# A change to a kernel

A Trainium2 kernel in raw Bass. Each change is traced through the code before it is run; then its result is given, and at the end why.

## The inputs

From the reference program:

~~~python
kernel_name = 'mk_gps_d1_gnn_r8_e74e28'
~~~

The reference program's inputs, by name, type and shape:

~~~text
x: float32 [6250, 256]
src: int32 [106250]
dst: int32 [106250]
edge_attr_16: float32 [106250, 16]
L0_gnn_W1: float32 [256, 256]
L0_gnn_b1: float32 [256]
L0_gnn_W2: float32 [256, 256]
L0_gnn_b2: float32 [256]
L0_gnn_eps: float32 [1]
L0_mix_wq: float32 [256, 256]
L0_mix_bq: float32 [256]
L0_mix_wk: float32 [256, 256]
L0_mix_bk: float32 [256]
L0_mix_wv: float32 [256, 256]
L0_mix_bv: float32 [256]
L0_mix_wo: float32 [256, 256]
L0_mix_bo: float32 [256]
L0_ffn_router_w: float32 [8, 256]
L0_ffn_w1: float32 [8, 256, 256]
L0_ffn_b1: float32 [8, 256]
L0_ffn_w2: float32 [8, 256, 256]
L0_ffn_b2: float32 [8, 256]
~~~

## The kernel

This version passes the check below. Parts that the changes do not touch are left out, as marked.

~~~python
from contextlib import ExitStack
import concourse.bass as bass
from concourse import mybir
F32 = mybir.dt.float32
F32R = mybir.dt.float32r
F16 = mybir.dt.float16
I32 = mybir.dt.int32
U32 = mybir.dt.uint32
ALU = mybir.AluOpType
ACT = mybir.ActivationFunctionType
AX_X = mybir.AxisListType.X
P = 128
D = 256
KH = D // P
N = 6250
NE = 8
HD = 32
TILES = -(-N // P)
LAST_ROWS = N - (TILES - 1) * P
SUPER = 2
STEPS = -(-TILES // SUPER)
E = 106250
J = 18
SEG = J * P
MAX_EXTRA = -(-E // SEG) - 1
# ... lines 26 to 28 left out
TABLE_SCALE = 2048.0
LN_EPS = 1e-5
NORM_EPS = 1e-6
LB = 8
LBATCHES = (TILES - 1) // LB
# ... lines 34 to 40 left out
        self.sem, self.per = sem, per
    def wait(self, eng, step, k):
        value = step * self.per + k
        if isinstance(value, int) and value <= 0:
            return
        eng.wait_ge(self.sem, value)
class Chain:
    def __init__(self, sem, per):
        self.sem, self.per, self.step, self.k = sem, per, 0, 0
    def begin(self, step):
        self.step, self.k = step, 0
# ... lines 52 to 54 left out
    def wait(self, eng):
        eng.wait_ge(self.sem, self.step * self.per + self.k)
def rows_of(tile):
    return LAST_ROWS if isinstance(tile, int) and tile == TILES - 1 else P
def tiles_of(step):
    return TILES - SUPER * step if isinstance(step, int) and step == STEPS - 1 else SUPER
def gps_layer(nc, x_d, src_d, dst_d, w, out_d):
    with ExitStack() as ctx:
        def sb(name, shape, dt=F32):
            return ctx.enter_context(nc.sbuf_tensor(name, shape, dt))
        def sem(name):
            return ctx.enter_context(nc.semaphore(name))
        xn_d = nc.dram_tensor("xn_scratch", [N, D], F32).ap()
        table_d = nc.dram_tensor("table_scratch", [N, 2 * D], F16).ap()
        ctl_d = nc.dram_tensor("control_scratch", [TILES, 2], I32).ap()
        rest_d = nc.dram_tensor("rest_scratch", [TILES * P, D], F32).ap()
# ... lines 71 to 74 left out
        kvwo = sb("kvwo", [P, 2, KH, D], F32R)
# ... lines 76 to 78 left out
        wo = sb("wo", [P, KH, D])
        stage_w = sb("stage_w", [P, 2, 2 * KH, D])
# ... lines 81 to 86 left out
        bg1 = sb("bg1", [P, KH])
# ... lines 88 to 93 stand in the diff
        dst_stage = sb("dst_stage", [P, 2, J], I32)
# ... lines 95 to 98 left out
        ident = sb("ident", [P, P])
        headmask = sb("headmask", [P, P])
        ones = sb("ones", [P, P])
        control = sb("control", [1, TILES, 2], I32)
        most = sb("most", [1, 1], I32)
        area = sb("area", [P, 7168])
        lx = area[:, 0:4096].rearrange("p (b t c) -> p b t c", b=2, t=LB)
        tokT = sb("tokT", [P, 2, 2, KH, 2 * P], F32R)
        lxn = [v.rearrange("p (t c) -> p t c", t=LB) for v in
               (area[:, 4096:6144], onehot[:, :, :, :].rearrange("p u j c -> p (u j c)")[:, 0:2 * LB * D].bitcast(F32))]
        def two(n, k=512):
# ... lines 110 to 118 stand in the diff
        kb = two(512).rearrange("p (u c) -> p u c", u=2)
        kr = two(1024).rearrange("p (u c) -> p u c", u=2)
        kf = two(1536).rearrange("p (u c) -> p u c", u=2)
        kvm = two(2048, KH * P).rearrange("p (k c) -> p k c", k=KH)
        kvmT = two(2304, KH * P).rearrange("p (k c) -> p k c", k=KH)
# ... lines 124 to 139 left out
        lnm = sb("lnm", [P, 2, LB])
# ... lines 141 to 147 stand in the diff
        hT = sb("hT", [P, 2, KH, 2 * P], F32R)
# ... lines 149 to 166 left out
        prec = sb("prec", [P, SUPER])
        wtop = sb("wtop", [P, SUPER, 2])
# ... lines 169 to 181 stand in the diff
        s_row = [sem("chunk_rows0"), sem("chunk_rows1")]
# ... lines 183 to 189 left out
        s_kf, s_kva, s_kv1 = sem("k_features"), sem("kv_accumulated"), sem("v_ones")
        s_kvx, s_kvy = sem("kvwo_vector"), sem("kvwo_tensor")
        s_kvz = sem("kvwo_scalar")
# ... lines 193 to 196 left out
        s_table = sem("table_complete")
        s_xidx, s_xdst, s_xbase = sem("rest_indices"), sem("rest_dst"), sem("rest_loaded")
        s_xhot, s_xsum, s_xadd, s_xout = sem("rest_onehot"), sem("rest_summed"), sem("rest_added"), sem("rest_stored")
        s_xchain = sem("rest_chain")
        s_xgath = [sem(f"rest_gathered{j}") for j in range(J)]
        s_wrs = sem("router_weights_split")
        s_gate = sem("gate_passed")
        def count(name, per):
            return Count(sem(name), per)
# ... lines 206 to 218 stand in the diff
        c_ln, c_tok, c_acc = count("ln2_scales", 1), count("tokens_normed", 1), count("acc_started", 1)
        c_tk, c_khi, c_klo = count("tokT_in_psum", 1), count("tokT_hi", 1), count("tokT_lo", 1)
# ... lines 221 to 226 left out
        def rows(s):
            return P if tiles_of(s) == SUPER else LAST_ROWS
        def super_rows(dram, s):
            if tiles_of(s) == 1:
                return dram[s * SUPER * P:N, :]
            return dram[bass.ds(s * (SUPER * P), SUPER * P), :].rearrange("(t p) c -> p t c", p=P)
        def super_buf(buf, s):
            return buf[0:LAST_ROWS, 0, :] if tiles_of(s) == 1 else buf
        def cut(buf, s):
            return buf[0:rows(s), 0:tiles_of(s)]
        def tokens(buf, s):
# ... lines 238 to 277 stand in the diff
            with eng.Fori(1, TILES // 2) as r:
# ... lines 279 to 287 left out
        weights = [([w["wk"], w["wv"]], "kv"), ([w["wq"], w["wg1"]], "q1"), ([w["wg2"]], "g2")]
        weights += [([w["we1"][e], w["we2"][e]], e) for e in range(NE)]
        PIECES = [0]
        for sources, _ in weights:
            PIECES.append(PIECES[-1] + len(sources))
        def parts(n, part):
            key = weights[n][1]
            if key == "kv":
                dst = [wkv[:, part, :, 0:D], wkv[:, part, :, D:2 * D]]
            elif key == "q1":
                dst = [wq[:, part], wg1[:, part]]
            elif key == "g2":
                dst = [wg2[:, part]]
# ... lines 301 to 306 stand in the diff
        @block.sync
        def _(sp):
# ... lines 309 to 312 left out
            def load_x(b):
                if b >= 2:
                    sp.wait_ge(s_lxn, b - 1)
                to = lx[:, b % 2] if b < LBATCHES else lx[0:LAST_ROWS, b % 2, 0, :]
                sp.dma_start(to, batch(x_d, b)).then_inc(s_lx[b % 2], 16)
# ... lines 318 to 326 stand in the diff
            sp.dma_start(d_cur, dst_d[0:P * CHUNKS].rearrange("(p c) -> p c", p=P)).then_inc(s_dst, 16)
            sp.dma_start(d_next, dst_d[1:P * CHUNKS + 1].rearrange("(p c) -> p c", p=P)).then_inc(s_dst, 16)
            sp.dma_start(d_last, w["last_dst"].broadcast_to([TILES, CHUNKS])).then_inc(s_dst, 16)
            load_w(1)
            sp.dma_start(wo[:, :, :], w["wo"].rearrange("(k p) n -> p k n", p=P)).then_inc(s_wo, 16)
            for b in range(LBATCHES + 1):
# ... lines 333 to 338 left out
                sp.wait_ge(s_llo, b + 1)
# ... lines 340 to 347 stand in the diff
                    sp.wait_ge(s_ctlo, 16)
# ... lines 349 to 351 left out
            sp.sem_inc(s_table, 1)
            sp.wait_ge(s_most, 1)
# ... lines 354 to 359 left out
            with sp.If(extra > 0):
                with sp.Fori(0, TILES) as tile:
                    sp.dma_start(rest_d[bass.ds(tile * P, P), :], bout2[:, :]).then_inc(s_xout, 16)
                    sp.wait_ge(s_xout, 16)
                    sp.sem_clear(s_xout)
                with sp.Fori(0, extra) as k:
                    with sp.Fori(0, TILES) as tile:
# ... lines 367 to 376 stand in the diff
                start = start_of(tile)
                if not (isinstance(r, int) and r == 0):
# ... lines 379 to 386 left out
        def _(pool):
# ... lines 388 to 405 left out
            for b in range(P // HD):
# ... lines 407 to 413 stand in the diff
                if n == 1:
# ... lines 415 to 447 left out
        def _(act):
            act.dma_start(bkv[:, 0, :], w["bk"].broadcast_to([P, D])).then_inc(s_bias, 16)
            act.dma_start(bkv[:, 1, :], w["bv"].broadcast_to([P, D])).then_inc(s_bias, 16)
            act.dma_start(bout[:, :], w["bg2"].broadcast_to([P, D])).then_inc(s_bias, 16)
            act.dma_start(bout2[:, :], w["bo"].broadcast_to([P, D])).then_inc(s_bias, 16)
            act.dma_start(bq[:, :], w["bq"]).then_inc(s_bias, 16)
            act.dma_start(bg1[:, :], w["bg1"]).then_inc(s_bias, 16)
            act.dma_start(be1[:, :, :], w["be1"]).then_inc(s_bias, 16)
# ... lines 456 to 461 stand in the diff
                act.wait_ge(s_lrs, b + 1)
                if b >= 2:
                    act.wait_ge(s_lout[b % 2], 32 * (b // 2))
                for t in range(nt):
                    last = act.activation(lxn[b % 2][0:r, t, :], lx[0:r, b % 2, t, :], ACT.Identity,
                                          bias=lnm[0:r, b % 2, t:t + 1], scale=lrs[0:r, b % 2, t:t + 1])
                last.then_inc(s_lxn, 1)
# ... lines 469 to 478 stand in the diff
                wait_tile(act, s_mt, j - 1)
                src = xn_d[j * P:j * P + rows_of(j), :] if isinstance(j, int) else xn_d[bass.ds(j * P, P), :]
                act.dma_start(mxn[0:rows_of(j), u, :], src).then_inc(s_mxn[u], 16)
            def split_mix(j, u):
                r = rows_of(j)
                act.wait_ge(s_mt, j + 1)
                wait_tile(act, s_kvp, j - 1)
                act.activation(mxT[:, u, 0, :, 0:r], halves(ps_mt[u])[:, :, 0:r], ACT.Copy).then_inc(s_mhi, 1)
            def mix_tile(j, u):
# ... lines 488 to 493 left out
                wait_tile(act, s_kf, j - 1)
# ... lines 495 to 515 stand in the diff
                    for half in range(KH):
                        last = act.activation(tokens(gact[:, i % 2], s)[:, half], tokens(halves(ps_l1[i % 2]), s)[:, half],
# ... lines 518 to 525 left out
                elif key == "combT":
                    c_ct.wait(act, s, 1)
                    n = SUPER * P if tiles_of(s) == SUPER else LAST_ROWS
                    act.activation(combT[:, 0:n], ps_g[2][0:NE, 0:n], ACT.Copy).then_inc(c_ctc.sem, 1)
                elif key == "trans":
                    c_x1.wait(act, s, 0)
                    act.dma_start(super_buf(xs, s), super_rows(x_d, s)).then_inc(c_xs.sem, 16)
                    c_tx.wait(act, s, 1)
                    c_q.wait(act, s, 0)
# ... lines 535 to 544 stand in the diff
                    last.then_inc(c_qneg.sem, 1)
                    c_qneg.wait(act, s, 1)
                    act.activation(tokens(ex, s), tokens(ex, s), ACT.Exp, scale=-1.0).then_inc(c_qexp.sem, 1)
                elif key == "gin1":
                    c_w1.wait(act, s, 1)
                    c_rlo.wait(act, s, 0)
                    for half in range(KH):
                        last = act.activation(tokens(rT, s)[:, half], tokens(halves(ps_g[0]), s)[:, half], ACT.Relu,
                                              bias=bg1[:, half:half + 1])
                    last.then_inc(c_r.sem, 1)
# ... lines 555 to 573 stand in the diff
                    for t in range(tiles_of(s)):
                        last = act.activation(tok[0:rows(s), t, :], acc[0:rows(s), v, t, :], ACT.Identity,
                                              bias=gnm[0:rows(s), t:t + 1], scale=gy[0:rows(s), t:t + 1])
# ... lines 577 to 579 left out
                    act.activation(tokens(tokT[:, v, 0], s), tokens(halves(ps_g[0]), s), ACT.Copy).then_inc(c_khi.sem, 1)
                elif key == "router":
                    c_top.wait(act, s, 1)
                    for t in range(tiles_of(s)):
# ... lines 584 to 589 stand in the diff
            act.dma_start(super_rows(out_d, last), super_buf(acc[:, last % 2], last)).then_inc(c_out.sem, 16)
            act.wait_ge(c_out.sem, 16 * STEPS)
        @block.tensor
        def _(pe):
            pe.wait_ge(s_const, 9 + P // HD)
# ... lines 595 to 613 left out
            def transposes_mix(j, u):
                r = rows_of(j)
                if isinstance(j, int):
                    pe.wait_ge(s_mxn[u], 16 * (j // 2 + 1))
                else:
                    pe.wait_ge(s_mxn[u], j * 8 + (16 - 8 * u))
                wait_tile(pe, s_mlo, j - 1)
                for k in range(KH):
                    last = pe.transpose(halves(ps_mt[u])[:, k, 0:r], mxn[0:r, u, k * P:(k + 1) * P], ident[0:r, 0:r])
                last.then_inc(s_mt, 1)
# ... lines 624 to 635 left out
            def accumulate_mix(j, u):
                r = rows_of(j)
                pe.wait_ge(s_kf, j + 1)
                pe.wait_ge(s_kb, 2 * j + 2)
                for k in range(KH):
                    last = pe.matmul(ps_kva[k][:, 0:P + 1], kf[0:r, u, k * P:(k + 1) * P], vf[0:r, u, k, 0:P + 1],
                                     start=isinstance(j, int) and j == 0, stop=isinstance(j, int) and j == TILES - 1,
                                     skip_group_check=True)
                last.then_inc(s_kva, 1)
            def mix_tile(j, u):
                if not beyond(j + 1):
                    transposes_mix(j + 1, 1 - u)
# ... lines 648 to 669 stand in the diff
# ... lines 670 to 687 left out
            def transposes(bank_, src, s):
                r = rows(s)
                for t in range(tiles_of(s)):
                    for k in range(KH):
                        last = pe.transpose(halves(bank_)[:, k, t * P:t * P + r], src[0:r, t, k * P:(k + 1) * P],
                                            ident[0:r, 0:r])
                return last
            def stage(key, s, i, v):
# ... lines 696 to 721 left out
                elif key == "trans":
                    c_xn2.wait(pe, s, 16)
                    c_khi.wait(pe, s, 0)
                    c_klo.wait(pe, s, 0)
# ... lines 726 to 732 stand in the diff
                    c_accb.wait(pe, s, 0)
                    product_T(ps_g[2], wq, xT, s).then_inc(c_q.sem, 1)
                elif key == "gin1":
                    c_hhi.wait(pe, s, 1)
                    c_hlo.wait(pe, s, 1)
# ... lines 738 to 747 stand in the diff
# ... lines 748 to 752 left out
                elif key == "tokT":
                    c_tok.wait(pe, s, 1)
                    c_r.wait(pe, s, 1)
                    transposes(ps_g[0], tok, s).then_inc(c_tk.sem, 1)
# ... lines 757 to 763 stand in the diff
                        for wp, ap in PASSES:
                            for k in range(KH):
                                last = pe.matmul(ps_g[1][0:r, t * NE:(t + 1) * NE], tokT[:, v, ap, k, t * P:t * P + r],
                                                 wr[:, wp, k, :], start=n == 0, stop=n == len(PASSES) * KH - 1,
                                                 skip_group_check=True)
                                n += 1
                    last.then_inc(c_lg.sem, 1)
                elif key == "agg" and i < tiles_of(s):
                    c_h.wait(pe, s, i)
# ... lines 773 to 778 stand in the diff
# ... lines 779 to 790 left out
            def small_values():
                dve.wait_ge(s_bias, 160)
                dve.tensor_tensor(bout[:, :], bout[:, :], bout2[:, :], ALU.add).then_inc(s_bprep, 1)
                dve.wait_ge(s_bprep, 1)
# ... lines 795 to 801 stand in the diff
# ... lines 802 to 880 left out
            dve.wait_ge(s_wrs, 1)
            dve.tensor_tensor(wr[:, 1], wr_f[:, :, :], wr[:, 0].bitcast(F32), ALU.subtract).then_inc(s_wrs, 1)
            def relative(u, tile):
                return dve.tensor_scalar(dst_rel[:, u, :], dst_stage[:, u, :],
                                         tile_base[:, tile:tile + 1] if isinstance(tile, int) else tile_base[:, bass.ds(tile, 1)],
                                         None, ALU.subtract)
# ... lines 887 to 895 stand in the diff
                    with dve.Fori(0, TILES) as tile:
                        dve.wait_ge(s_xdst, 16)
                        dve.sem_clear(s_xdst)
                        relative(0, tile).then_inc(s_xchain, 1)
                        dve.wait_ge(s_xchain, 1)
                        onehots(0).then_inc(s_xhot, 1)
                        dve.wait_ge(s_xsum, 1)
# ... lines 903 to 912 stand in the diff
                dve.tensor_tensor(mxT[:, u, 1, :, 0:r], halves(ps_mt[u])[:, :, 0:r], mxT[:, u, 0, :, 0:r].bitcast(F32),
                                  ALU.subtract).then_inc(s_mlo, 1)
            def mix_tile(j, u):
# ... lines 916 to 919 left out
                wait_tile(dve, s_kva, j - 1)
                dve.tensor_tensor(kb[0:r, u, :], ps_kvp[u][0:r, 0:D], bkv[0:r, 0, :], ALU.add).then_inc(s_kb, 1)
                dve.tensor_tensor(vf[0:r, u, :, 0:P], halves(ps_kvp[u])[0:r, 1, :].rearrange("p (k c) -> p k c", k=KH),
                                  bkv[0:r, 1, :].rearrange("p (k c) -> p k c", k=KH), ALU.add).then_inc(s_kb, 1)
# ... lines 924 to 943 stand in the diff
            def lo_part(parts_, whole, s):
                return dve.tensor_tensor(tokens(parts_[:, 1], s), tokens(whole, s), tokens(parts_[:, 0], s).bitcast(F32), ALU.subtract)
            def stage(key, s, i, v):
                r, nt = rows(s), tiles_of(s)
                if key == "hot" and i < nt:
# ... lines 949 to 952 left out
# ... lines 953 to 971 stand in the diff
                elif key == "l2":
# ... lines 973 to 979 left out
                elif key == "bias2":
                    c_b2.wait(dve, s, 1)
                    c_acc.wait(dve, s, 1)
                    dve.tensor_tensor(cut(acc[:, v], s), cut(halves(ps_g[2]), s), cut(acc[:, v], s), ALU.add).then_inc(c_accb.sem, 1)
                elif key == "trans":
# ... lines 985 to 991 stand in the diff
                        last = dve.scalar_tensor_tensor(out=tokens(qf, s)[:, half], in0=tokens(halves(ps_g[2]), s)[:, half],
                                                        scalar=bq1[:, half:half + 1], in1=tokens(ex, s)[:, half],
                                                        op0=ALU.add, op1=ALU.max)
                    last.then_inc(c_qf.sem, 1)
                elif key == "gin1":
# ... lines 997 to 1007 stand in the diff
# ... lines 1008 to 1010 left out
                    dve.tensor_tensor(cut(xs, s), cut(xs, s), bout[0:r, :].rearrange("p (o c) -> p o c", o=1).broadcast_to([r, nt, D]),
                                      ALU.add).then_inc(c_xb.sem, 1)
# ... lines 1013 to 1035 left out
                elif key == "router":
# ... lines 1037 to 1066 left out
                    for n, pick in enumerate((pick0, pick1)):
                        inc(dve.tensor_tensor(pick[0:r, 0:nt, :], pick[0:r, 0:nt, :],
                                              wtop[0:r, 0:nt, n:n + 1].broadcast_to([r, nt, NE]), ALU.mult))
                    wait()
# ... lines 1071 to 1076 stand in the diff
           L0_ffn_w2, L0_ffn_b2):
# ... lines 1078 to 1104 left out
~~~

## The check

Each version is built for the chip and then run in the instruction-level simulator with its race detector on. The run must end, and the outputs must be finite and agree with the reference within bounds. A version can fail by a data race, a semaphore race, a deadlock, NaN or inf, wrong values, a read of memory that it has not written, or a refusal by the build. The simulator fills memory that was never written with NaN and refuses most reads of bytes that still belong to an earlier tile.

## Change 1, to the kernel above

~~~diff
--- before.py
+++ after.py
@@ -88,6 +88,7 @@
         be1 = sb("be1", [P, NE, KH])
         be2 = sb("be2", [NE, D])
         eps1 = sb("eps1", [P, 1])
+        own_scale = sb("own_scale", [P, 1])
         ring = sb("ring", [P, 2, J, 2 * D], F16)
         onehot = sb("onehot", [P, 2, J, P], F16)
         idx_stage = sb("idx_stage", [P, 2, J], I32)
@@ -110,9 +111,9 @@
             return area[:, n:n + k]
         def view(n):
             return two(n).rearrange("p (t c) -> p t c", t=2)
-        xs, xn2, xe, h = view(0), view(512), view(1024), view(1536)
-        rT, ex, qf, nrm = view(2048), view(2560), view(3072), view(3584)
-        qs, tok = view(4096), view(4608)
+        rT, ex, qf, tok, qs = view(0), view(512), view(1024), view(1536), view(2048)
+        h = [view(2560), view(3072)]
+        xa, xn2, xs = view(3584), view(4096), view(4608)
         acc = two(5120, 1024).rearrange("p (u t c) -> p u t c", u=2, t=2)
         gact = two(6144, 1024).rearrange("p (u t c) -> p u t c", u=2, t=2)
         mxn = two(0).rearrange("p (u c) -> p u c", u=2)
@@ -141,7 +142,7 @@
         cs = sb("cs", [P, 16])
         ctl_i = sb("ctl_i", [P, 2], I32)
         row_i = sb("row_i", [P, 2], I32)
-        ksm = sb("ksm", [P, KH, P])
+        ksm = sb("ksm", [P, KH, P // HD])
         ksum = sb("ksum", [P, KH])
         xT = sb("xT", [P, 2, KH, 2 * P], F32R)
         mxT = xT[:, :, :, :].rearrange("p a k c -> p (a k c)").rearrange("p (u a k c) -> p u a k c", u=2, a=2, k=KH)
@@ -169,13 +170,15 @@
         pick0 = sb("pick0", [P, SUPER, NE])
         pick1 = sb("pick1", [P, SUPER, NE])
         wr_f = sb("wr_f", [P, KH, NE])
+        n8 = sb("n8", [P, SUPER, KH, P // HD])
+        rn8 = sb("rn8", [P, SUPER, KH, P // HD])
         comb = sb("comb", [P, 2, SUPER, NE])
         combT = sb("combT", [NE, 2 * P])
         bank = [ctx.enter_context(nc.psum_tensor(f"bank{i}", [P, 512], F32)) for i in range(8)]
         ps_l1, ps_l2, ps_agg, ps_g = bank[0:2], bank[2:4], bank[4], bank[5:8]
         ps_kvp, ps_kva, ps_mt = bank[0:2], bank[2:4], bank[5:7]
         s_bias, s_wload, s_wo = sem("bias_loaded"), [sem("weights_loaded0"), sem("weights_loaded1")], sem("wo_loaded")
-        s_whi, s_wlo = sem("weight_hi"), sem("weight_lo")
+        s_whi, s_wlo, s_wlo2 = sem("weight_hi"), sem("weight_lo"), sem("weight_lo_late")
         s_const, s_bprep = sem("constants"), sem("biases_prepared")
         s_dst, s_ctlchain, s_viol = sem("dst_loaded"), sem("control_chain"), sem("violations_summed")
         s_ctlo, s_ctl, s_most = sem("control_stored"), sem("control_loaded"), sem("control_complete")
@@ -206,13 +209,14 @@
         c_rel, c_hot = count("dst_relative", 2), count("onehot_ready", 2)
         c_rest, c_xr = count("rest_reloaded", 16), count("rest_joined", 1)
         c_xs, c_xn2 = count("x_loaded", 16), count("xn_loaded", 16)
-        c_xe, c_agg, c_h = count("xn_scaled", 1), count("segment_summed", 2), count("h_ready", 2)
+        c_xa, c_agg, c_h = count("own_xn_loaded", 16), count("segment_summed", 2), count("h_ready", 2)
         c_hp = count("h_first_part", 2)
         c_tx, c_th = count("xT_in_psum", 1), count("hT_in_psum", 1)
         c_xhi, c_xlo = count("xT_hi", 1), count("xT_lo", 1)
         c_hhi, c_hlo = count("hT_hi", 1), count("hT_lo", 1)
         c_q, c_qneg, c_qexp, c_qf = count("q_product", 1), count("q_negative", 1), count("q_exp", 1), count("q_features", 1)
         c_w1, c_r, c_rhi, c_rlo = count("gin1_product", 1), count("gin1_relu", 1), count("gin1_hi", 1), count("gin1_lo", 1)
+        c_nx, c_nt = count("reciprocals_spread", 1), count("reciprocals_transposed", 1)
         c_n, c_ne, c_nr, c_qs = count("norm_product", 1), count("norm_eps", 1), count("norm_reciprocal", 1), count("q_normed", 1)
         c_qhi, c_qlo = count("q_hi", 1), count("q_lo", 1)
         c_o, c_xb, c_x1 = count("layer_product", 1), count("x_plus_bias", 1), count("residual1", 1)
@@ -238,40 +242,60 @@
             return buf[:, :, 0:(SUPER * P if tiles_of(s) == SUPER else LAST_ROWS)]
         def halves(b):
             return b[:, :].rearrange("p (t c) -> p t c", t=2)
-        ORDER = ["hot 0", "l1 0", "combT", "l1 1", "store", "bias2", "trans", "loadxn", "l1 2", "l2 0",
-                 "q", "l1 3", "l2 1", "gin1", "l1 4", "l2 2", "norm", "hot 1", "agg 0", "l1 5", "l2 3",
+        ORDER = ["hot 0", "l1 0", "combT", "l1 1", "store", "bias2", "trans", "loadxn", "loadxa", "l1 2", "l2 0",
+                 "q", "l1 3", "l2 1", "gin1", "l1 4", "l2 2", "norm", "hot 1", "agg 0", "l1 5", "l2 3", "norm2",
                  "out", "l1 6", "l2 4", "agg 1", "l1 7", "l2 5", "tokT", "l2 6", "router", "l2 7"]
-        STAGE = {"hot": "a", "agg": "a", "loadxn": "a", "l1": "m", "l2": "m", "combT": "m", "bias2": "m",
-                 "store": "m", "trans": "g", "q": "g", "gin1": "g", "norm": "g", "out": "g", "tokT": "g",
-                 "router": "g"}
+        STAGE = {"hot": "a", "agg": "a", "loadxa": "a", "l1": "m", "l2": "m", "combT": "m", "bias2": "m",
+                 "store": "m", "loadxn": "p", "trans": "g", "q": "g", "gin1": "g", "norm": "g", "norm2": "g",
+                 "out": "g", "tokT": "g", "router": "g"}
+        AHEAD = {"a": 2, "p": 1, "g": 0, "m": -1}
         LOOP_FROM = 2
-        TURNS = (STEPS - 1 - 2 - LOOP_FROM) // 2
+        TURNS = (STEPS - 1 - AHEAD["a"] - LOOP_FROM) // 2
         def main_program(eng, stage_fn):
-            def step(a, g, m, u):
+            def step(n, u):
                 for name in ORDER:
                     key, *arg = name.split()
-                    s = {"a": a, "g": g, "m": m}[STAGE[key]]
-                    if s is not None:
-                        stage_fn(key, s, int(arg[0]) if arg else None, 1 - u if STAGE[key] == "g" else u)
-            def alone(n):
-                step(*(n - k if 0 <= n - k < STEPS else None for k in range(3)), n % 2)
-            for n in range(LOOP_FROM + 2):
-                alone(n)
+                    ahead = AHEAD[STAGE[key]]
+                    s = n + ahead
+                    if not (isinstance(n, int) and not 0 <= s < STEPS):
+                        stage_fn(key, s, int(arg[0]) if arg else None, (u + ahead) % 2)
+            for n in range(LOOP_FROM):
+                step(n, n % 2)
             with eng.Fori(0, TURNS) as turn:
                 for b in range(2):
-                    step(*(turn * 2 + (LOOP_FROM + b + k) for k in (2, 1, 0)), b)
-            for n in range(LOOP_FROM + 2 + 2 * TURNS, STEPS + 2):
-                alone(n)
+                    step(turn * 2 + (LOOP_FROM + b), b)
+            for n in range(LOOP_FROM + 2 * TURNS, STEPS + 1):
+                step(n, n % 2)
+        EARLY_W = 7
+        BESIDE = {1: ("w", EARLY_W), 3: ("w", EARLY_W + 1), 5: ("w", EARLY_W + 2), 7: ("w", EARLY_W + 3),
+                  11: ("a", 0, 0), 21: ("a", 0, 1), 31: ("a", 1, 0), 41: ("a", 1, 1)}
         MIX_AHEAD = 3
-        MIX_TURNS = (TILES - 1 - MIX_AHEAD) // 2
-        def mix_program(eng, tile_fn):
-            tile_fn(0, 0)
-            tile_fn(1, 1)
-            with eng.Fori(1, MIX_TURNS) as turn:
-                tile_fn(turn * 2, 0)
-                tile_fn(turn * 2 + 1, 1)
-            for j in range(2 * MIX_TURNS, TILES):
-                tile_fn(j, j % 2)
+        MIX_LOOP = 8
+        def mix_program(eng, tile_fn, weight_fn, stage_fn):
+            def hook(j):
+                if j in BESIDE:
+                    kind, *arg = BESIDE[j]
+                    if kind == "w":
+                        weight_fn(*arg)
+                    else:
+                        s, i = arg
+                        if i == 0:
+                            stage_fn("loadxa", s, None, s % 2)
+                        stage_fn("hot", s, i, s % 2)
+                        stage_fn("agg", s, i, s % 2)
+            end = (TILES - 1 - MIX_AHEAD) // 2 * 2
+            j = 0
+            while j < TILES:
+                stop = min([t + 1 for t in BESIDE if t >= j] + [end])
+                if MIX_LOOP <= j < end and stop - j >= 4:
+                    with eng.Fori(j // 2, stop // 2) as turn:
+                        tile_fn(turn * 2, 0)
+                        tile_fn(turn * 2 + 1, 1)
+                    j = stop
+                else:
+                    tile_fn(j, j % 2)
+                    j += 1
+                hook(j - 1)
         def pair_program(eng, tile_fn):
             for u in range(2):
                 tile_fn(u, 0, u)
@@ -301,6 +325,9 @@
             else:
                 dst = [we1[:, part, key], we2[:, part, key]]
             return [(d, stage_w[:, n % 2, i * KH:(i + 1) * KH, :]) for i, d in enumerate(dst)]
+        def staged(n):
+            return [(source.rearrange("(k p) n -> p k n", p=P), stage_w[:, n % 2, i * KH:(i + 1) * KH, :])
+                    for i, source in enumerate(weights[n][0])]
         def loaded_pieces(n):
             return sum(PIECES[i + 1] - PIECES[i] for i in range(n % 2, n + 1, 2))
         block = ctx.enter_context(nc.Block())
@@ -318,9 +345,8 @@
             def load_w(n):
                 if n >= 2:
                     sp.wait_ge(s_wlo, PIECES[n - 1])
-                for i, source in enumerate(weights[n][0]):
-                    sp.dma_start(stage_w[:, n % 2, i * KH:(i + 1) * KH, :],
-                                 source.rearrange("(k p) n -> p k n", p=P)).then_inc(s_wload[n % 2], 16)
+                for source, to in staged(n):
+                    sp.dma_start(to, source).then_inc(s_wload[n % 2], 16)
             load_x(0)
             load_w(0)
             load_x(1)
@@ -340,8 +366,7 @@
                 rows16 = ltab[0:LAST_ROWS, b % 2, 0].rearrange("p h c -> p (h c)") if last else \
                     ltab[:, b % 2].rearrange("p t h c -> p t (h c)")
                 sp.dma_start(batch(table_d, b), rows16).then_inc(s_lout[b % 2], 16)
-                for n in range(2 * b + 2, min(2 * b + 4, len(weights))):
-                    load_w(n)
+                load_w(b + 2)
                 if b == 3:
                     sp.wait_ge(s_ctlchain, CTL_CHAIN)
                     sp.dma_start(ctl_d, ctl_i[0:TILES, :]).then_inc(s_ctlo, 16)
@@ -367,10 +392,10 @@
                         start = start_of(tile)
                         sp.dma_start(idx_stage[:, 0, :], segment(src_d, start + (k * SEG + SEG))).then_inc(s_xidx, 16)
                         sp.dma_start(dst_stage[:, 0, :], segment(dst_d, start + (k * SEG + SEG))).then_inc(s_xdst, 16)
-                        sp.dma_start(xe[:, 0, :], rest_d[bass.ds(tile * P, P), :]).then_inc(s_xbase, 16)
+                        sp.dma_start(xa[:, 0, :], rest_d[bass.ds(tile * P, P), :]).then_inc(s_xbase, 16)
                         sp.wait_ge(s_xadd, 1)
                         sp.sem_clear(s_xadd)
-                        sp.dma_start(rest_d[bass.ds(tile * P, P), :], xe[:, 0, :]).then_inc(s_xout, 16)
+                        sp.dma_start(rest_d[bass.ds(tile * P, P), :], xa[:, 0, :]).then_inc(s_xout, 16)
                         sp.wait_ge(s_xout, 16)
                         sp.sem_clear(s_xout)
             def indices(tile, r, u):
@@ -407,7 +432,7 @@
                 pool.wait_ge(s_const, 9 + b)
                 pool.memset(headmask[b * HD:(b + 1) * HD, b * HD:(b + 1) * HD], 1.0).then_inc(s_const, 1)
             pool.wait_ge(s_const, 9 + P // HD)
-            for n in range(len(weights)):
+            for n in range(EARLY_W):
                 pool.wait_ge(s_whi, PIECES[n + 1])
                 for (lo, whole), (hi, _) in zip(parts(n, 1), parts(n, 0)):
                     pool.tensor_tensor(out=lo, in0=whole, in1=hi.bitcast(F32), op=ALU.subtract).then_inc(s_wlo, 1)
@@ -456,6 +481,16 @@
             act.dma_start(be2[:, :], w["be2"]).then_inc(s_bias, 16)
             act.dma_start(eps1[:, :], w["eps"].broadcast_to([P, 1])).then_inc(s_bias, 16)
             act.dma_start(wr_f[:, :, :], w["wr"]).then_inc(s_bias, 16)
+            def weight_hi(n):
+                act.wait_ge(s_wload[n % 2], 16 * loaded_pieces(n))
+                for hi, whole in parts(n, 0):
+                    act.activation(hi, whole, ACT.Copy).then_inc(s_whi, 1)
+            def weight_beside(n):
+                weight_hi(n)
+                if EARLY_W < n < len(weights) - 1:
+                    act.wait_ge(s_wlo2, PIECES[n] - PIECES[EARLY_W])
+                    for source, to in staged(n + 1):
+                        act.dma_start(to, source).then_inc(s_wload[(n + 1) % 2], 16)
             for b in range(LBATCHES + 1):
                 nt = LB if b < LBATCHES else 1
                 r = P if b < LBATCHES else LAST_ROWS
@@ -469,10 +504,8 @@
                 act.wait_ge(s_lxn, b + 1)
                 act.activation(ltab[0:r, b % 2, 0:nt, 0, :], lxn[b % 2][0:r, 0:nt, :], ACT.Copy,
                                scale=TABLE_SCALE).then_inc(s_lhi, 1)
-                for n in range(2 * b, min(2 * b + 2, len(weights))):
-                    act.wait_ge(s_wload[n % 2], 16 * loaded_pieces(n))
-                    for hi, whole in parts(n, 0):
-                        act.activation(hi, whole, ACT.Copy).then_inc(s_whi, 1)
+                if b < EARLY_W:
+                    weight_hi(b)
             act.wait_ge(s_bias, 160)
             act.activation(wr[:, 0], wr_f[:, :, :], ACT.Copy).then_inc(s_wrs, 1)
             def load_mix(j, u):
@@ -495,21 +528,16 @@
                 act.activation(kr[0:r, u, :], kb[0:r, u, :], ACT.Relu, scale=-1.0).then_inc(s_kr, 1)
                 act.wait_ge(s_kr, j + 1)
                 act.activation(kr[0:r, u, :], kr[0:r, u, :], ACT.Exp, scale=-1.0).then_inc(s_ke, 1)
-            act.wait_ge(s_table, 1)
-            act.wait_ge(s_most, 1)
-            act_extra = act.value_load(most[0:1, 0:1], min_val=0, max_val=MAX_EXTRA)
-            load_mix(0, 0)
-            load_mix(1, 1)
-            split_mix(0, 0)
-            load_mix(2, 0)
-            mix_program(act, mix_tile)
-            act.wait_ge(s_kvy, 2)
-            act.activation(kvwo[:, 0, :, :], halves(ps_g[1]), ACT.Copy).then_inc(s_kvz, 1)
             def stage(key, s, i, v):
                 if key == "loadxn":
                     c_tx.wait(act, s, 0)
-                    c_xe.wait(act, s, 0)
                     act.dma_start(super_buf(xn2, s), super_rows(xn_d, s)).then_inc(c_xn2.sem, 16)
+                elif key == "loadxa":
+                    c_h.wait(act, s, 0)
+                    act.dma_start(super_buf(xa, s), super_rows(xn_d, s)).then_inc(c_xa.sem, 16)
+                    with act.If(act_extra > 0):
+                        c_th.wait(act, s, -1)
+                        act.dma_start(super_buf(h[v], s), super_rows(rest_d, s)).then_inc(c_rest.sem, 16)
                 elif key == "l1":
                     c_l1.wait(act, s, i + 1)
                     c_glo.wait(act, s, i - 1)
@@ -535,10 +563,11 @@
                     act.activation(tokens(xT[:, 0], s), tokens(halves(ps_g[0]), s), ACT.Copy).then_inc(c_xhi.sem, 1)
                     c_th.wait(act, s, 1)
                     c_w1.wait(act, s, 0)
-                    act.activation(tokens(hT[:, 0], s), tokens(halves(ps_g[1]), s), ACT.Copy).then_inc(c_hhi.sem, 1)
+                    act.activation(tokens(hT[:, 0], s), tokens(halves(ps_g[1]), s), ACT.Copy,
+                                   scale=1.0 / TABLE_SCALE).then_inc(c_hhi.sem, 1)
                 elif key == "q":
                     c_q.wait(act, s, 1)
-                    c_qf.wait(act, s, 0)
+                    c_nt.wait(act, s, 0)
                     for half in range(KH):
                         last = act.activation(tokens(ex, s)[:, half], tokens(halves(ps_g[2]), s)[:, half], ACT.Relu,
                                               bias=nbq[:, half:half + 1], scale=-1.0)
@@ -555,19 +584,14 @@
                     c_r.wait(act, s, 1)
                     c_o.wait(act, s, 0)
                     act.activation(tokens(rTs[:, 0], s), tokens(rT, s), ACT.Copy).then_inc(c_rhi.sem, 1)
-                elif key == "norm":
-                    c_n.wait(act, s, 1)
-                    c_qs.wait(act, s, 0)
-                    act.activation(tokens(nrm, s), tokens(halves(ps_g[1]), s), ACT.Copy, bias=NORM_EPS).then_inc(c_ne.sem, 1)
+                elif key == "norm2":
+                    c_nr.wait(act, s, 1)
+                    r, nt = rows(s), tiles_of(s)
+                    act.activation(ex[0:r, 0:nt].rearrange("p t (h c) -> p (t h) c", c=HD),
+                                   rn8[0:r, 0:nt].rearrange("p t k h -> p (t k h)").rearrange("p (h o) -> p h o", o=1).broadcast_to(
+                                       [r, nt * D // HD, HD]), ACT.Copy).then_inc(c_nx.sem, 1)
                     c_qs.wait(act, s, 1)
                     act.activation(tokens(qTs[:, 0], s), tokens(qs, s), ACT.Copy).then_inc(c_qhi.sem, 1)
-                elif key == "agg" and i == 0:
-                    c_xn2.wait(act, s, 16)
-                    c_h.wait(act, s, 0)
-                    act.activation(cut(xe, s), cut(xn2, s), ACT.Copy, scale=eps1[0:rows(s), 0:1]).then_inc(c_xe.sem, 1)
-                    with act.If(act_extra > 0):
-                        c_th.wait(act, s, 0)
-                        act.dma_start(super_buf(h, s), super_rows(rest_d, s)).then_inc(c_rest.sem, 16)
                 elif key == "tokT":
                     c_ln.wait(act, s, 1)
                     c_acc.wait(act, s, 0)
@@ -584,6 +608,17 @@
                         last = act.activation(etop[0:rows(s), t, :], top[0:rows(s), t, :], ACT.Exp,
                                               bias=ntop[0:rows(s), t:t + 1], accum_out=esum[0:rows(s), t:t + 1])
                     last.then_inc(c_et.sem, 1)
+            act.wait_ge(s_table, 1)
+            act.wait_ge(s_most, 1)
+            act_extra = act.value_load(most[0:1, 0:1], min_val=0, max_val=MAX_EXTRA)
+            load_mix(0, 0)
+            load_mix(1, 1)
+            split_mix(0, 0)
+            load_mix(2, 0)
+            stage("loadxn", 0, None, 0)
+            mix_program(act, mix_tile, weight_beside, stage)
+            act.wait_ge(s_kvy, 2)
+            act.activation(kvwo[:, 0, :, :], halves(ps_g[1]), ACT.Copy).then_inc(s_kvz, 1)
             main_program(act, stage)
             last = STEPS - 1
             c_add.wait(act, last, NE)
@@ -648,22 +683,6 @@
                 project_mix(j, u)
                 if not (isinstance(j, int) and j == 0):
                     accumulate_mix(j - 1, 1 - u)
-            pe.wait_ge(s_wlo, PIECES[1])
-            pe.wait_ge(s_kv1, 2)
-            transposes_mix(0, 0)
-            mix_program(pe, mix_tile)
-            accumulate_mix(TILES - 1, (TILES - 1) % 2)
-            pe.wait_ge(s_kvx, 3)
-            for k in range(KH):
-                last = pe.transpose(ps_g[0][:, k * P:(k + 1) * P], kvm[:, k, :], ident[:, :])
-            last.then_inc(s_kvy, 1)
-            pe.wait_ge(s_kvx, 4)
-            pe.wait_ge(s_wo, 16)
-            for k in range(KH):
-                last = pe.matmul(halves(ps_g[1])[:, k, :], kvmT[:, k, :], wo[:, k, :], start=True, stop=True)
-            last.then_inc(s_kvy, 1)
-            pe.wait_ge(s_wlo, PIECES[-1])
-            pe.wait_ge(s_wrs, 2)
             def product_T(bank_, weight, act_parts, s):
                 for half in range(KH):
                     n = 0
@@ -726,7 +745,7 @@
                     transposes(ps_g[0], xn2, s).then_inc(c_tx.sem, 1)
                     c_h.wait(pe, s, tiles_of(s))
                     c_top.wait(pe, s, 0)
-                    transposes(ps_g[1], h, s).then_inc(c_th.sem, 1)
+                    transposes(ps_g[1], h[v], s).then_inc(c_th.sem, 1)
                 elif key == "q":
                     c_xhi.wait(pe, s, 1)
                     c_xlo.wait(pe, s, 1)
@@ -738,10 +757,18 @@
                     product_T(ps_g[0], wg1, hT, s).then_inc(c_w1.sem, 1)
                 elif key == "norm":
                     c_qf.wait(pe, s, 1)
-                    for k in range(KH):
-                        last = pe.matmul(tokens(halves(ps_g[1]), s)[:, k], ksm[:, k, :], tokens(qf, s)[:, k],
-                                         start=True, stop=True, skip_group_check=True)
+                    c_hhi.wait(pe, s, 1)
+                    c_hlo.wait(pe, s, 1)
+                    r = rows(s)
+                    for t in range(tiles_of(s)):
+                        for k in range(KH):
+                            c = (t * KH + k) * (P // HD)
+                            last = pe.matmul(ps_g[1][0:r, c:c + P // HD], qf[:, k, t * P:t * P + r], ksm[:, k, :],
+                                             start=True, stop=True, skip_group_check=True)
                     last.then_inc(c_n.sem, 1)
+                elif key == "norm2":
+                    c_nx.wait(pe, s, 1)
+                    transposes(ps_g[1], ex, s).then_inc(c_nt.sem, 1)
                 elif key == "out":
                     c_rhi.wait(pe, s, 1)
                     c_rlo.wait(pe, s, 1)
@@ -757,7 +784,7 @@
                 elif key == "router":
                     c_khi.wait(pe, s, 1)
                     c_klo.wait(pe, s, 1)
-                    c_ne.wait(pe, s, 1)
+                    c_qs.wait(pe, s, 1)
                     r = rows(s)
                     for t in range(tiles_of(s)):
                         n = 0
@@ -773,6 +800,23 @@
                     c_hot.wait(pe, s, i + 1)
                     pe.wait_ge(s_gath[i], s * (16 * J) + 16 * J)
                     segment_sum(i).then_inc(c_agg.sem, 1)
+            pe.wait_ge(s_wlo, PIECES[1])
+            pe.wait_ge(s_kv1, 2)
+            transposes_mix(0, 0)
+            mix_program(pe, mix_tile, lambda n: None, stage)
+            accumulate_mix(TILES - 1, (TILES - 1) % 2)
+            pe.wait_ge(s_kvx, 3)
+            for k in range(KH):
+                last = pe.transpose(ps_g[0][:, k * P:(k + 1) * P], kvm[:, k, :], ident[:, :])
+            last.then_inc(s_kvy, 1)
+            pe.wait_ge(s_kvx, 4)
+            pe.wait_ge(s_wo, 16)
+            for k in range(KH):
+                last = pe.matmul(halves(ps_g[1])[:, k, :], kvmT[:, k, :], wo[:, k, :], start=True, stop=True)
+            last.then_inc(s_kvy, 1)
+            pe.wait_ge(s_wlo, PIECES[EARLY_W])
+            pe.wait_ge(s_wlo2, PIECES[-1] - PIECES[EARLY_W])
+            pe.wait_ge(s_wrs, 2)
             main_program(pe, stage)
         @block.vector
         def _(dve):
@@ -795,7 +839,9 @@
                 dve.memset(bout2[:, :], 0.0).then_inc(s_bprep, 1)
                 dve.tensor_scalar(nbq[:, :], bq[:, :], -1.0, None, ALU.mult).then_inc(s_bprep, 1)
                 dve.tensor_scalar(bq1[:, :], bq[:, :], 1.0, None, ALU.add).then_inc(s_bprep, 1)
-                dve.tensor_scalar(eps1[:, :], eps1[:, :], 1.0, None, ALU.add).then_inc(s_bprep, 1)
+                dve.tensor_scalar(eps1[:, :], eps1[:, :], 1.0, TABLE_SCALE, ALU.add, ALU.mult).then_inc(s_bprep, 1)
+                dve.wait_ge(s_bprep, 5)
+                dve.tensor_copy(own_scale[:, :], eps1[:, :]).then_inc(s_bprep, 1)
             chain = [0]
             def l_inc(ins):
                 ins.then_inc(s_lchain, 1)
@@ -887,9 +933,8 @@
             def onehots(u):
                 return dve.tensor_tensor(onehot[:, u], iota_h[:, :].rearrange("p (o c) -> p o c", o=1).broadcast_to([P, J, P]),
                                          dst_rel[:, u, :].rearrange("p (c o) -> p c o", o=1).broadcast_to([P, J, P]), ALU.is_equal)
-            def add_sum(to, base, part, r):
-                return dve.scalar_tensor_tensor(out=to, in0=ps_agg[0:r, part * D:(part + 1) * D], scalar=1.0 / TABLE_SCALE,
-                                                in1=base, op0=ALU.mult, op1=ALU.add)
+            def sum_part(part, r):
+                return ps_agg[0:r, part * D:(part + 1) * D]
             extra = dve.value_load(most[0:1, 0:1], min_val=0, max_val=MAX_EXTRA)
             with dve.If(extra > 0):
                 with dve.Fori(0, extra):
@@ -903,10 +948,15 @@
                         dve.sem_clear(s_xsum)
                         dve.wait_ge(s_xbase, 16)
                         dve.sem_clear(s_xbase)
-                        add_sum(xe[:, 0, :], xe[:, 0, :], 0, P).then_inc(s_xchain, 1)
+                        dve.tensor_tensor(xa[:, 0, :], sum_part(0, P), xa[:, 0, :], ALU.add).then_inc(s_xchain, 1)
                         dve.wait_ge(s_xchain, 2)
                         dve.sem_clear(s_xchain)
-                        add_sum(xe[:, 0, :], xe[:, 0, :], 1, P).then_inc(s_xadd, 1)
+                        dve.tensor_tensor(xa[:, 0, :], sum_part(1, P), xa[:, 0, :], ALU.add).then_inc(s_xadd, 1)
+                dve.memset(own_scale[:, :], 1.0).then_inc(s_bprep, 1)
+            def weight_beside(n):
+                dve.wait_ge(s_whi, PIECES[n + 1])
+                for (lo, whole), (hi, _) in zip(parts(n, 1), parts(n, 0)):
+                    dve.tensor_tensor(lo, whole, hi.bitcast(F32), ALU.subtract).then_inc(s_wlo2, 1)
             def split_mix(j, u):
                 r = rows_of(j)
                 dve.wait_ge(s_mhi, j + 1)
@@ -924,20 +974,6 @@
                 dve.wait_ge(s_ke, j + 1)
                 dve.scalar_tensor_tensor(out=kf[0:r, u, :], in0=kb[0:r, u, :], scalar=0.0, in1=kr[0:r, u, :],
                                          op0=ALU.max, op1=ALU.add).then_inc(s_kf, 1)
-            split_mix(0, 0)
-            mix_program(dve, mix_tile)
-            dve.wait_ge(s_kva, TILES)
-            for k in range(KH):
-                dve.tensor_tensor(kvm[:, k, :], ps_kva[k][:, 0:P], headmask[:, :], ALU.mult)
-                last = dve.tensor_copy(ksum[:, k:k + 1], ps_kva[k][:, P:P + 1])
-            last.then_inc(s_kvx, 1)
-            dve.wait_ge(s_kvx, 1)
-            for k in range(KH):
-                dve.tensor_scalar(ksm[:, k, :], headmask[:, :], ksum[:, k:k + 1], None, ALU.mult).then_inc(s_kvx, 1)
-            dve.wait_ge(s_kvy, 1)
-            dve.tensor_copy(kvmT[:, :, :], ps_g[0][:, 0:KH * P].rearrange("p (k c) -> p k c", k=KH)).then_inc(s_kvx, 1)
-            dve.wait_ge(s_kvz, 1)
-            dve.tensor_tensor(kvwo[:, 1, :, :], halves(ps_g[1]), kvwo[:, 0, :, :].bitcast(F32), ALU.subtract).then_inc(s_kvx, 1)
             gchain = Chain(s_gchain, G_CHAIN)
             def gate():
                 dve.sem_inc(s_gate, 1)
@@ -953,19 +989,21 @@
                     c_agg.wait(dve, s, i - 1)
                     onehots(i).then_inc(c_hot.sem, 1)
                 elif key == "agg" and i < nt:
-                    c_xe.wait(dve, s, 1)
+                    c_xa.wait(dve, s, 16)
                     if i == 0:
                         gate()
                         with dve.If(extra > 0):
                             c_rest.wait(dve, s, 16)
-                            dve.tensor_tensor(cut(xe, s), cut(xe, s), cut(h, s), ALU.add).then_inc(c_xr.sem, 1)
+                            dve.scalar_tensor_tensor(out=cut(xa, s), in0=cut(xa, s), scalar=eps1[0:r, 0:1], in1=cut(h[v], s),
+                                                     op0=ALU.mult, op1=ALU.add).then_inc(c_xr.sem, 1)
                             c_xr.wait(dve, s, 1)
                             gate()
-                    c_th.wait(dve, s, 0)
+                    c_th.wait(dve, s, -1)
                     c_agg.wait(dve, s, i + 1)
-                    add_sum(h[0:r, i, :], xe[0:r, i, :], 0, r).then_inc(c_hp.sem, 1)
+                    dve.scalar_tensor_tensor(out=h[v][0:r, i, :], in0=xa[0:r, i, :], scalar=own_scale[0:r, 0:1],
+                                             in1=sum_part(0, r), op0=ALU.mult, op1=ALU.add).then_inc(c_hp.sem, 1)
                     c_hp.wait(dve, s, i + 1)
-                    add_sum(h[0:r, i, :], h[0:r, i, :], 1, r).then_inc(c_h.sem, 1)
+                    dve.tensor_tensor(h[v][0:r, i, :], sum_part(1, r), h[v][0:r, i, :], ALU.add).then_inc(c_h.sem, 1)
                 elif key == "l1":
                     c_ghi.wait(dve, s, i + 1)
                     lo_part(gT[:, i % 2], gact[:, i % 2], s).then_inc(c_glo.sem, 1)
@@ -985,7 +1023,9 @@
                     c_xhi.wait(dve, s, 1)
                     lo_part(xT, halves(ps_g[0]), s).then_inc(c_xlo.sem, 1)
                     c_hhi.wait(dve, s, 1)
-                    lo_part(hT, halves(ps_g[1]), s).then_inc(c_hlo.sem, 1)
+                    dve.scalar_tensor_tensor(out=tokens(hT[:, 1], s), in0=tokens(halves(ps_g[1]), s), scalar=1.0 / TABLE_SCALE,
+                                             in1=tokens(hT[:, 0], s).bitcast(F32), op0=ALU.mult,
+                                             op1=ALU.subtract).then_inc(c_hlo.sem, 1)
                 elif key == "q":
                     c_qexp.wait(dve, s, 1)
                     for half in range(KH):
@@ -997,11 +1037,16 @@
                     c_rhi.wait(dve, s, 1)
                     lo_part(rTs, rT, s).then_inc(c_rlo.sem, 1)
                 elif key == "norm":
+                    c_n.wait(dve, s, 1)
+                    dve.tensor_scalar(n8[0:r, 0:nt], ps_g[1][0:r, 0:nt * D // HD].rearrange("p (t k h) -> p t k h", t=nt, k=KH),
+                                      NORM_EPS, None, ALU.add).then_inc(c_ne.sem, 1)
                     c_ne.wait(dve, s, 1)
-                    dve.reciprocal(tokens(nrm, s), tokens(nrm, s)).then_inc(c_nr.sem, 1)
-                    c_nr.wait(dve, s, 1)
+                    c_nx.wait(dve, s, 0)
+                    dve.reciprocal(rn8[0:r, 0:nt], n8[0:r, 0:nt]).then_inc(c_nr.sem, 1)
+                elif key == "norm2":
+                    c_nt.wait(dve, s, 1)
                     c_qhi.wait(dve, s, 0)
-                    dve.tensor_tensor(tokens(qs, s), tokens(qf, s), tokens(nrm, s), ALU.mult).then_inc(c_qs.sem, 1)
+                    dve.tensor_tensor(tokens(qs, s), tokens(halves(ps_g[1]), s), tokens(qf, s), ALU.mult).then_inc(c_qs.sem, 1)
                     c_qhi.wait(dve, s, 1)
                     lo_part(qTs, qs, s).then_inc(c_qlo.sem, 1)
                 elif key == "out":
@@ -1071,6 +1116,20 @@
                     c_ct.wait(dve, s, -1)
                     dve.tensor_tensor(comb[0:r, v, 0:nt, :], pick0[0:r, 0:nt, :], pick1[0:r, 0:nt, :], ALU.add).then_inc(c_comb.sem, 1)
                     assert nt < SUPER or gchain.k == G_CHAIN, gchain.k
+            split_mix(0, 0)
+            mix_program(dve, mix_tile, weight_beside, stage)
+            dve.wait_ge(s_kva, TILES)
+            for k in range(KH):
+                dve.tensor_tensor(kvm[:, k, :], ps_kva[k][:, 0:P], headmask[:, :], ALU.mult)
+                last = dve.tensor_copy(ksum[:, k:k + 1], ps_kva[k][:, P:P + 1])
+            last.then_inc(s_kvx, 1)
+            dve.wait_ge(s_kvx, 1)
+            for k in range(KH):
+                dve.tensor_scalar(ksm[:, k, :], headmask[:, ::HD], ksum[:, k:k + 1], None, ALU.mult).then_inc(s_kvx, 1)
+            dve.wait_ge(s_kvy, 1)
+            dve.tensor_copy(kvmT[:, :, :], ps_g[0][:, 0:KH * P].rearrange("p (k c) -> p k c", k=KH)).then_inc(s_kvx, 1)
+            dve.wait_ge(s_kvz, 1)
+            dve.tensor_tensor(kvwo[:, 1, :, :], halves(ps_g[1]), kvwo[:, 0, :, :].bitcast(F32), ALU.subtract).then_inc(s_kvx, 1)
             main_program(dve, stage)
 def kernel(x, src, dst, edge_attr_16, L0_gnn_W1, L0_gnn_b1, L0_gnn_W2, L0_gnn_b2, L0_gnn_eps, L0_mix_wq, L0_mix_bq,
            L0_mix_wk, L0_mix_bk, L0_mix_wv, L0_mix_bv, L0_mix_wo, L0_mix_bo, L0_ffn_router_w, L0_ffn_w1, L0_ffn_b1,
~~~

### Trace

1. Hunks, in order.
- `own_scale` [P,1] is added. In `area`: `rT` 0, `ex` 512, `qf` 1024, `tok` 1536, `qs` 2048, `h[0]` 2560, `h[1]` 3072, `xa` 3584, `xn2` 4096, `xs` 4608. `xe` and `nrm` go.
- `ksm` shrinks to 4 columns per half; `n8`, `rn8` are new. Semaphores `s_wlo2`, `c_xa`, `c_nx`, `c_nt` are added and `c_xe` goes.
- The program runs "a" two steps ahead, "p" one, "m" one behind. The mix program gains hooks for weights 7 to 10 and for segment sums of steps 0 and 1.
- sync loads one weight per batch, and the rest path uses `xa`. gpsimd splits seven weights.
- scalar: `weight_beside`, `loadxa`, scaled `hT`, `norm2`. tensor: small norm matmuls and transposes of `ex`. vector: unscaled sums, `own_scale`, new norm.

2. Main program. TILES is 49, STEPS 25, and TURNS is (25-1-2-2)//2 = 10. Trips n=0,1 are unrolled, the loop covers n=2..21, and 22..25 are unrolled. The largest looped "a" step is 23, so the one-tile step 24 is an int at n=22. At n=25 only "m" runs, on step 24. Steps "a" 0 and 1 are done in the mix, and `stage("loadxn", 0, None, 0)` supplies "p" 0. Parity `(u + ahead) % 2` equals the parity of s. All steps are covered once.

3. Mix program. `end` is 44. Tiles 0..7 are unrolled with hooks after 1, 3, 5, 7. At j=8 the stop is 12, so Fori(4,6) covers 8..11, then hook 11. Next come 12..21, 22..31, 32..41, each with its hook. At j=42 only two tiles remain to 44, so 42..48 are unrolled. The tensor wait `j * 8 + (16 - 8 * u)` gives 16t+16 in both parities, agreeing with the int form. No tile is skipped.

4. Weights. Eleven entries exist. sync loads 0 and 1, then `load_w(b + 2)` for b=0..6 loads 2..8. The last waits for `s_wlo` at PIECES[7], which gpsimd reaches with n=0..6. scalar runs `weight_hi(b)` for b=0..6, before the wait of the same batch, so that cycle does not form. Hook 1 handles 7. Hook 3 handles 8 and, after `act.wait_ge(s_wlo2, PIECES[n] - PIECES[EARLY_W])`, loads 9 over slot 1. Vector has then split 7, and did so after `s_whi`, so both readers of the slot are finished. Weight 10 follows at hook 5 in the same way. Can `s_wload` be met by the wrong increments? Weight 9 is issued only after scalar has passed weight 7's wait on that semaphore, and 10 after 8's. tensor waits for both totals before the main program.

5. Do the hooks deadlock? At hook 11 tensor needs `c_hot`, which vector raises after its tile 11; vector's tile 11 needs the transpose of 12 and the projection of 11, both issued inside tensor's tile 11. Vector needs `c_xa`, issued by scalar in its own hook without a positive wait at s=0. At hook 31 `c_h.wait(act, 1, 0)` asks for 2, raised by vector at hooks 11 and 21. The gathers need sync and gpsimd, and gpsimd's weight loop now ends with the LN phase. The visible waits make progress.

6. Memory in the mix. `mxn`, `kb`, `kr`, `kf` use 0..2048, and `kvm`, `kvmT` 2048..2560. `h`, `xa` and `xn2` begin at 2560, clear of them. `lx` and `lxn` are finished when scalar passes `s_table`. The sums use bank 4, while the mix uses 0..3 and 5, 6. The definition of `vf` is among the lines left out, so its address cannot be checked. After the mix, `ex`, `qf`, `tok`, `qs` and `rT` overwrite mix views only behind tensor work issued after the mix.

7. Reuse of `xa`, `h`, `xn2`. `loadxa` of s waits for 2s increments of `c_h`, so every earlier sum has read `xa`. `c_th.wait(dve, s, -1)` asks for s-1 transposes, meaning step s-2, the last user of `h[v]`; with s=n+2 that is step n, transposed earlier in the same trip. `xn2` of step n+1 waits for `c_tx` at n+1. The removed `c_xe` wait guarded a scalar read of `xn2` that is also gone.

8. Scaling. `eps1` becomes 2048(1+eps), and `own_scale` copies it after `dve.wait_ge(s_bprep, 5)`; the increments are 1 add, 2 memset, 3 nbq, 4 bq1, 5 eps1. `h` is thus 2048 times its old value. `hT` high takes `scale=1.0 / TABLE_SCALE`, and the low part multiplies by the same before subtracting. With extra edges, `xa` is scaled first and `own_scale` is set to 1.0. The values agree. No printed vector wait names the sixth `s_bprep`, but vector waits on increments of its own later instructions stand between that write and hook 11.

9. Norm. Each matmul has `qf[:, k, t*P:t*P+r]` as stationary and 4 columns of `ksm`, giving [r,4] at column (2t+k)*4. `n8` reads them as t, k, h. `headmask[:, ::HD]` picks one column per head block, so head h receives the ksum of its own 32 channels. `norm2` spreads the reciprocals by 32 into `ex`, whose channel k*128+h*32+c agrees, and transposes back to channel by token. Each start clears bits, not data, as the Trainium skill's PSUM page says, so neighbouring columns survive.

10. Order around bank 6 and `ex`. tensor waits for `c_hhi` and `c_hlo` before the norm writes. `c_ne` precedes `c_nr`, then `c_nx`, then the transposes, so `n8` has been read. The router waits for `c_qs`, after the last read of the transposes. The next `q` waits `c_nt.wait(act, s, 0)` before rewriting `ex`, and the reciprocal waits `c_nx` before rewriting `rn8`. The vector multiply takes one PSUM and one SBUF input, which is legal.

11. Extra edges. Could scalar load `xa` while sync's last rest store still reads it? The printed lines show no direct wait; vector leaves its loop after `s_xadd`. For these inputs this matters only if a tile holds more than 18*128 = 2304 edges. The mean is 106250/49, about 2168, so the branch probably does not run, and several mix tiles come between.

12. Space falls: `ksm` gives back 992 bytes per partition against 132 added. The riskiest new access is the sums into `h` and `xa` during the mix. It is closed by the offsets from 2560 up and by `c_h.wait(act, s, 0)`, except for the unseen `vf`. No failure follows from the printed lines, so a pass is forecast.

Verdict before the run: it passes the check (chance of passing: 80 in 100).

### Result

The version failed with a data race.

~~~text
PsumBankConflict: PSUM bank conflict (core 0): Activation READ(bank6) and the earlier PE WRITE(bank6) both use PSUM bank 6, partitions 0-31, and nothing orders them: the earlier instruction is PE instruction #575 and engine Activation is only synchronized with PE instructions through #567.
Prior Instruction I-2782 :  PE Matmult out=[dt.float32@bank6_set+384:[[512, 128], [1, 128]]] in=[dt.float32@ident_set:[[128, 128], [1, 128]], dt.float32@area_set+2944:[[7168, 128], [1, 128]]] start_tensor_calc=True stop_tensor_calc=True is_transpose=True tile_size=(128, 128) tile_position=(0, 0)  update:S[hT_in_psum]++1
Current Instruction I-1279 : ACT Activation wait:S[kvwo_tensor]>=2 out=[dt.float32r@kvwo_set:[[1024, 128], [1, 512]]] in=[dt.float32@bank6_set:[[512, 128], [1, 512]], 0, 1, 0] func=ActivationFunctionType.Copy  update:S[kvwo_scalar]++1
~~~

## Trying a fix

The message sets scalar's read of bank 6 into `kvwo[:, 0]` after `s_kvy` 2 (I-1279) against PE's write from `area+2944` (I-2782). Since 2944 is 2560+256+128, the write is the last transpose of `h[0]` into `ps_g[1]`, in "trans" of step 0. PE used to stop there at `c_h.wait(pe, s, tiles_of(s))`, because vector raised `c_h` only in the main program, after `s_kvz`. The change's hook calls `stage_fn("agg", s, i, s % 2)` raise it inside the mix, and `stage("loadxn", 0, None, 0)` supplies `xn2`, so PE meets no wait on those readers. PE needs a wait covering scalar's copy and vector's `kvwo[:, 1]` subtraction, both of bank 6. `s_kvx` reaches 5 (1+2+1+1) after both. Waiting before `main_program` keeps the sums early.

~~~diff
--- before.py
+++ after.py
@@ -815,4 +815,5 @@
                 last = pe.matmul(halves(ps_g[1])[:, k, :], kvmT[:, k, :], wo[:, k, :], start=True, stop=True)
             last.then_inc(s_kvy, 1)
+            pe.wait_ge(s_kvx, 5)
             pe.wait_ge(s_wlo, PIECES[EARLY_W])
             pe.wait_ge(s_wlo2, PIECES[-1] - PIECES[EARLY_W])
~~~

The fifth `s_kvx` increment belongs to vector's last read of bank 6, which follows `s_kvz` and hence scalar's copy, so both reads precede every PE write of the main program. Neither reader waits for main-program work, and both `s_kvy` increments are issued before the new wait, so no cycle forms. No space is added. The remaining risk is a later fault hidden by this one, in the new norm path, the scaled values or the left-out lines. Chance of passing: 80 in 100.

The patched version passed the check.

The pass bears out the cause and shows that a count of 5 is reached and suffices, on the check alone, as the patched version was not run on a chip. The patch cures the fault and keeps the early sums. It orders slightly more than the fault needs: the step 0 transposes of `xn2` into bank 5 now wait too, though only the bank 6 ones need it. The pass alone does not show whether the extra-edge branch ran.

## Why change 1 failed

The deciding rule is the Trainium skill's PSUM page: two engines on one bank and quadrant need a semaphore between them, whatever their addresses. Before the change, vector's program order supplied it. On a chip, an overlap can raise `PSUM_COLLISION` and give the copy wrong data. The transposes could also replace the product before it is read.

The trace in hindsight. Step 10 looked at bank 6 only among the main program's stages and never asked who still reads it as the main program begins. Step 6 listed the mix's banks as "0..3 and 5, 6" but checked only that bank 4, used by the moved sums, is not among them.

Step 7 checked that `c_h` protects `xa`, but not what raising `c_h` earlier takes away. The moved tensor block shows the gap: after the second `last.then_inc(s_kvy, 1)` it waits only on `s_wlo`, `s_wlo2` and `s_wrs`. Bank 5 was covered by `pe.wait_ge(s_kvx, 4)`, since the fourth increment follows the `kvmT` copy.

Step 12 named the wrong riskiest access. Its "No failure follows from the printed lines" is false, because the write, both reads and the waits between them are printed. Step 11 leaned partly on "several mix tiles come between", which orders nothing. Whether a left-out line orders the last rest store before scalar's load of `xa` stays open.

To carry over. When work is moved ahead of a phase boundary, list every wait in the later phase that its semaphore now meets early, and check which readers of a shared PSUM bank that wait had been ordering by queue position on another engine.
